# A change to a kernel

A Trainium2 kernel in raw Bass. Each change is traced through the code before it is run; then its result is given, and at the end why.

## The inputs

From the reference program:

~~~python
kernel_name = 'mk_vit_tower_postln_d2_tok_img768_r4_0d3096'
~~~

The reference program's inputs, by name, type and shape:

~~~text
x: float32 [64, 96, 96, 3]
L0_tok_W_proj: float32 [768, 192]
L0_tok_b_proj: float32 [192]
L0_tok_pos_table: float32 [36, 192]
L0_attn_W_Q: float32 [12, 192, 64]
L0_attn_b_Q: float32 [12, 64]
L0_attn_W_K: float32 [12, 192, 64]
L0_attn_b_K: float32 [12, 64]
L0_attn_W_V: float32 [12, 192, 64]
L0_attn_b_V: float32 [12, 64]
L0_attn_W_O: float32 [12, 64, 192]
L0_attn_b_O: float32 [192]
L0_ffn_gumbel_weights: float32 [3]
L0_ffn_n1l_g: float32 [192]
L0_ffn_n1l_b: float32 [192]
L0_ffn_n1s_g: float32 [192]
L0_ffn_n1s_b: float32 [192]
L0_ffn_w_qkv: float32 [192, 576]
L0_ffn_w_proj: float32 [192, 192]
L0_ffn_b_proj: float32 [192]
L0_ffn_n2l_g: float32 [192]
L0_ffn_n2l_b: float32 [192]
L0_ffn_n2s_g: float32 [192]
L0_ffn_n2s_b: float32 [192]
L0_ffn_w_fc1: float32 [192, 768]
L0_ffn_b_fc1: float32 [768]
L0_ffn_w_fc2: float32 [768, 192]
L0_ffn_b_fc2: float32 [192]
L1_attn_w_qkv: float32 [576, 192]
L1_attn_b_qkv: float32 [576]
L1_attn_w_proj: float32 [192, 192]
L1_attn_b_proj: float32 [192]
L1_ffn_router_w: float32 [192, 8]
L1_ffn_w_gate: float32 [8, 192, 192]
L1_ffn_w_up: float32 [8, 192, 192]
L1_ffn_w_down: float32 [8, 192, 192]
L1_ffn_ws_gate: float32 [192, 768]
L1_ffn_ws_up: float32 [192, 768]
L1_ffn_ws_down: float32 [768, 192]
L1_ffn_sg_w: float32 [192, 1]
L1_ffn_sg_b: float32 [1]
~~~

## The kernel

This version passes the check below. Parts that the changes do not touch are left out, as marked.

~~~python
from contextlib import ExitStack
import numpy as np
import concourse.bass as bass
import concourse.mybir as mybir
F32 = mybir.dt.float32
F32R = mybir.dt.float32r
U32 = mybir.dt.uint32
ALU = mybir.AluOpType
ACT = mybir.ActivationFunctionType
AX = mybir.AxisListType
P = 128
IMAGES, SIDE, PATCH = 64, 96, 16
SEQ = (SIDE // PATCH) ** 2
# ... lines 14 to 17 left out
HEADS = 12
# ... lines 19 to 23 left out
UNIT = 2 * SEQ
UNITS = 4
TILE = 96
TILES = 3
WIDE = UNITS * UNIT
HB = HEADS // 2
# ... lines 30 to 62 left out
def rows(v, p):
    return v.rearrange("(a n) -> a n", a=1).to_broadcast([p, v.shape[0]])
# ... lines 65 to 77 left out
            self._made[name] = self._nc.alloc_semaphore(name=f"{self._prefix}_{name}")
        return self._made[name]
def attention_stage(nc, psum, ident, neg_half, name, src, dst, n_iter, dh, hb_rows, w_q, w_k, w_v,
                    bias_hk, q_bias, k_bias, q_scale, parts, postnorm, side=None):
    share = n_iter // len(parts)
    prenorm = parts[0][2] is not None
    heads_per_chunk = P // hb_rows
    chunks = HEADS // heads_per_chunk
    v_banks = 2 if dh == 64 else 1
    v_cols = HEADS * dh // v_banks
    with Sems(nc, name) as S, ExitStack() as ctx:
        def sb(nm, shape, dt=F32):
            return ctx.enter_context(nc.sbuf_tensor(f"{name}_{nm}", shape, dt))
        x_tok = sb("x_tok", [TILE, TILES, D])
        res_tok = sb("res_tok", [TILE, TILES, D])
        residual = sb("residual", [TILE, TILES, D])
        y = sb("y", [TILE, TILES, D])
        xs = SplitX(sb, "x", WIDE)
        q = [sb(f"q{c}", [P, WIDE]) for c in range(chunks)]
        k_diag = sb("k_diag", [P, chunks, UNITS, heads_per_chunk, UNIT])
        v = [sb(f"v{s}", [UNIT, HEADS, hb_rows]) for s in range(UNITS)]
        prob = [sb(f"prob{s}", [UNIT, HEADS, UNIT]) for s in range(UNITS)]
        row_max = [sb(f"row_max{s}", [UNIT, HEADS]) for s in range(UNITS)]
# ... lines 101 to 108 stand in the diff
        var_eps = sb("var_eps", [TILE, TILES])
        rstd = sb("rstd", [TILE, TILES])
        if prenorm:
            x_hat = sb("x_hat", [TILE, TILES, D])
            x_aff_a, x_aff_b = sb("x_aff_a", [P, WIDE]), sb("x_aff_b", [DB, WIDE])
            pre_stats = sb("pre_stats", [TILE, TILES, 6])
            pre_mv = sb("pre_mv", [TILE, TILES, 2])
            pre_var = sb("pre_var", [TILE, TILES])
            pre_rstd = sb("pre_rstd", [TILE, TILES])
        def bank(b):
# ... lines 119 to 125 stand in the diff
        qk_bank = [c % 2 for c in range(chunks)] + [(1 - last_q, 7, last_q)[n % 3] for n in range(chunks)]
        before = [max((d for d in range(c) if qk_bank[d] == qk_bank[c]), default=None)
                  for c in range(2 * chunks)]
        block = ctx.enter_context(nc.Block())
        @block.sync
        def _(sp):
            def load_x(i):
                sp.wait_ge(S["x_hat_ready" if prenorm else "x_transposed"], i)
                sp.dma_start(x_tok[:, :, :], src(i)).then_inc(S["x_loaded"], 16)
            def load_residual(i):
                sp.wait_ge(S["residual_ready"], i)
                sp.dma_start(res_tok[:, :, :], src(i)).then_inc(S["res_loaded"], 16)
            def store(i):
                sp.wait_ge(S["y_ready" if postnorm else "attn_added"], TILES * i + TILES)
                sp.dma_start(dst(i), y[:, :, :]).then_inc(S["y_stored"], 16)
            sp.dma_start(x_tok[:, :, :], src(0)).then_inc(S["x_loaded"], 16)
            sp.dma_start(res_tok[:, :, :], src(0)).then_inc(S["res_loaded"], 16)
            load_x(1)
            if side:
                side.load_start(sp)
            def step(i):
                if side:
                    side.load_step(sp, i)
                if not isinstance(i, int) or i < n_iter - 2:
                    load_x(i + 2)
                if not isinstance(i, int) or i < n_iter - 1:
                    load_residual(i + 1)
                store(i)
            with sp.Fori(0, n_iter - 2) as i:
                step(i)
            step(n_iter - 2)
            step(n_iter - 1)
            sp.wait_ge(S["y_stored"], 16 * n_iter)
        @block.gpsimd
        def _(pool):
            nc.gpsimd.memset(k_diag[:, :, :, :, :].rearrange("p c s j t -> p (c s j t)"), 0.0
                             ).then_inc(S["keys_cleared"], 1)
            if dh < hb_rows:
                for s in range(UNITS):
                    nc.gpsimd.memset(v[s][:, :, dh:hb_rows], 1.0).then_inc(S["values_padded"], 1)
            def shift(i, s):
                for b in range(2):
                    pool.wait_ge(S["max_done"], 2 * (UNITS * i + s) + b + 1)
                    hs = slice(b * HB, (b + 1) * HB)
                    nc.gpsimd.tensor_tensor(prob[s][:, hs, :], prob[s][:, hs, :],
# ... lines 171 to 176 stand in the diff
                pool.wait_ge(S["attn_added"], TILES * i)
                nc.gpsimd.tensor_tensor(residual[:, :, :], res_tok[:, :, :],
                                        out_bias.rearrange("p (a n) -> p a n", a=1)
                                        .to_broadcast([TILE, TILES, D]), ALU.add
                                        ).then_inc(S["residual_ready"], 1)
            def pre_pow(i):
                pool.wait_ge(S["pre_var_ready"], i + 1)
                nc.gpsimd.tensor_tensor(pre_rstd[:, :], pre_var[:, :],
                                        neg_half[0:TILE, 0:TILES], ALU.pow
                                        ).then_inc(S["pre_rstd_ready"], 1)
            def out_pow(i, t):
                if postnorm:
                    pool.wait_ge(S["var_ready"], TILES * i + t + 1)
# ... lines 190 to 205 stand in the diff
                pre_pow(0)
                pre_pow(1)
            if side:
# ... lines 209 to 214 stand in the diff
                    body(i, part, False, True)
            body(n_iter - 2, part, False, False)
            body(n_iter - 1, part, True, False)
        @block.tensor
        def _(pe):
            def transpose_x(i):
                pe.wait_ge(S["x_loaded"], 16 * i + 16)
                if prenorm:
                    pe.wait_ge(S["x_hat_ready"], i + 1)
                pe.wait_ge(S["v_evacuated"], UNITS * i)
                tok = x_hat if prenorm else x_tok
                for t in range(TILES):
                    nc.tensor.transpose(bank(0)[:, t * TILE:(t + 1) * TILE], tok[:, t, 0:P],
                                        ident[0:TILE, 0:TILE])
                    last = nc.tensor.transpose(bank(1)[0:DB, t * TILE:(t + 1) * TILE], tok[:, t, P:D],
                                               ident[0:TILE, 0:TILE])
                last.then_inc(S["x_transposed"], 1)
            def project_qk(i, c0, c1):
                for c in range(c0, c1):
                    if c == 0:
                        pe.wait_ge(S["x_split"], i + 1)
                    elif before[c] is not None:
# ... lines 237 to 244 stand in the diff
                                ).then_inc(S["qk_done"], 1)
            def scores(i, s):
                if s == 0:
                    pe.wait_ge(S["qk_evacuated"], 2 * chunks * (i + 1))
                    pe.wait_ge(S["k_half_evacuated"], chunks * (i + 1))
                toks = slice(s * UNIT, (s + 1) * UNIT)
                pe.wait_ge(S["scores_biased"], 2 * (UNITS * i + s))
                for b in range(2):
                    for c in range(chunks):
                        h0 = max(c * heads_per_chunk, b * HB)
                        h1 = min((c + 1) * heads_per_chunk, (b + 1) * HB)
                        if h0 < h1:
                            j0, j1 = h0 - c * heads_per_chunk, h1 - c * heads_per_chunk
                            last = nc.tensor.matmul(scores_bank(2 + b)[:, h0 - b * HB:h1 - b * HB, :],
                                                    q[c][:, toks], k_diag[:, c, s, j0:j1, :],
                                                    start=True, stop=True)
                    last.then_inc(S["scores_done"], 1)
            def values(i, s):
                pe.wait_ge(S["v_evacuated"], UNITS * i + s)
                toks = slice(s * UNIT, (s + 1) * UNIT)
                for b in range(v_banks):
                    last = x_by_weight(nc, bank(b)[0:UNIT, 0:v_cols], xs, toks, w_v,
                                       slice(b * v_cols, (b + 1) * v_cols))
# ... lines 268 to 281 stand in the diff
                    pe.wait_ge(S["attn_added"], TILES * i + 1)
                for h in range(HEADS):
                    if h % HB == 0:
                        pe.wait_ge(S["prob_t_evacuated"], 2 * (UNITS * i + s) + h // HB + 1)
                    c, r = h // heads_per_chunk, (h % heads_per_chunk) * hb_rows
# ... lines 287 to 305 stand in the diff
                last.then_inc(S["out_done"], 1)
            def body(i, part, last):
                for s in range(2):
                    scores(i, s + 2)
                    transpose_prob(i, s)
                    values(i, s + 2)
# ... lines 312 to 323 stand in the diff
                transpose_prob(i, 3)
                if not last:
# ... lines 326 to 332 stand in the diff
                if not last:
                    values(i + 1, 1)
                project_out(i, 2, part)
            if dh < hb_rows:
                pe.wait_ge(S["values_padded"], UNITS)
            transpose_x(0)
            project_qk(0, 0, 2 * chunks)
            for s in range(2):
                scores(0, s)
                values(0, s)
            for part in range(len(parts)):
                end = (part + 1) * share
                last = end == n_iter
                with pe.Fori(part * share, end - last) as i:
                    body(i, part, False)
            body(n_iter - 1, part, True)
        @block.scalar
        def _(act):
            def round_x(i, part):
                act.wait_ge(S["x_transposed"], i + 1)
                if prenorm:
                    ga, gb, ba, bb = parts[part][2]
                    nc.scalar.activation(x_aff_a[:, :], bank(0)[:, 0:WIDE], ACT.Identity, bias=ba, scale=ga
                                         ).then_inc(S["x_affine"], 1)
                    nc.scalar.activation(x_aff_b[:, :], bank(1)[0:DB, 0:WIDE], ACT.Identity, bias=bb,
                                         scale=gb).then_inc(S["x_affine"], 1)
                    act.wait_ge(S["x_affine"], 2 * i + 2)
                    nc.scalar.activation(xs.a_hi[:, :], x_aff_a[:, :], ACT.Copy).then_inc(S["x_rounded"], 1)
                    nc.scalar.activation(xs.b[0:DB, :], x_aff_b[:, :], ACT.Copy).then_inc(S["x_rounded"], 1)
                else:
                    nc.scalar.activation(xs.a_hi[:, :], bank(0)[:, 0:WIDE], ACT.Copy
                                         ).then_inc(S["x_rounded"], 1)
                    nc.scalar.activation(xs.b[0:DB, :], bank(1)[0:DB, 0:WIDE], ACT.Copy
                                         ).then_inc(S["x_rounded"], 1)
            def copy_chunk(out, rows_, b, bias, n, scale):
                in_ = bank(b)[rows_, 0:WIDE]
                if len(out.shape) == 3:
                    in_ = in_.rearrange("p (s t) -> p s t", s=UNITS)
                if bias is None:
                    return nc.scalar.activation(out, in_, ACT.Copy, scale=scale)
                return nc.scalar.activation(out, in_, ACT.Identity, bias=bias[rows_, n:n + 1], scale=scale)
            def copy_qk(i, c0, c1):
                for c in range(c0, c1):
                    act.wait_ge(S["qk_done"], 2 * chunks * i + c + 1)
                    if c < chunks:
                        ins = copy_chunk(q[c][:, :], slice(0, P), qk_bank[c], q_bias, c, q_scale)
                    else:
                        n = c - chunks
                        for j in range(heads_per_chunk // 2):
                            rows_ = slice(j * hb_rows, (j + 1) * hb_rows)
                            ins = copy_chunk(k_diag[rows_, n, :, j, :], rows_, qk_bank[c], k_bias, n, 1.0)
                    ins.then_inc(S["qk_evacuated"], 1)
            def copy_v(i, s):
                act.wait_ge(S["v_done"], UNITS * i + s + 1)
                src_ = psum[0:UNIT, 0:v_banks * BANK].rearrange("p (b n) -> p b n", b=v_banks)[
                    :, :, 0:v_cols].rearrange("p b (h e) -> p b h e", e=dh)
                out = v[s][:, :, :].rearrange("p (b h) e -> p b h e", b=v_banks)[:, :, :, 0:dh]
                nc.scalar.activation(out, src_, ACT.Copy).then_inc(S["v_evacuated"], 1)
            def exponentiate(i, s):
                for b in range(2):
                    act.wait_ge(S["shifted"], 2 * (UNITS * i + s) + b + 1)
                    part = prob[s][:, b * HB:(b + 1) * HB, :]
                    nc.scalar.activation(part, part, ACT.Exp).then_inc(S["exp_done"], 1)
            def copy_prob_t(i, s):
                for b in range(2):
# ... lines 398 to 438 stand in the diff
            act.wait_ge(S["keys_cleared"], 1)
            copy_qk(0, 0, 2 * chunks)
            copy_v(0, 0)
            copy_v(0, 1)
            exponentiate(0, 0)
            for part in range(len(parts)):
                with act.Fori(max(0, part * share - 1), (part + 1) * share - 1) as i:
                    body(i, part, False)
            body(n_iter - 1, None, True)
        @block.vector
        def _(dve):
            def pre_stat(i):
                dve.wait_ge(S["x_loaded"], 16 * i + 16)
                for t in range(TILES):
                    nc.vector.bn_stats(pre_stats[:, t, :], x_tok[:, t, :]).then_inc(S["pre_stats_ready"], 1)
                for t in range(TILES):
                    wait_apart(dve, S["pre_stats_ready"], TILES * i + t + 1)
                    nc.vector.bn_aggr(pre_mv[:, t, :], pre_stats[:, t, :]).then_inc(S["pre_mv_ready"], 1)
                dve.wait_ge(S["pre_mv_ready"], TILES * (i + 1))
                nc.vector.tensor_scalar(pre_var[:, :], pre_mv[:, :, 1], EPS, None, ALU.add
                                        ).then_inc(S["pre_var_ready"], 1)
            def pre_norm(i):
                dve.wait_ge(S["pre_rstd_ready"], i + 1)
                dve.wait_ge(S["x_transposed"], i)
                for t in range(TILES):
                    last = nc.vector.tensor_scalar(x_hat[:, t, :], x_tok[:, t, :], pre_mv[:, t, 0:1],
                                                   pre_rstd[:, t:t + 1], ALU.subtract, ALU.mult)
                last.then_inc(S["x_hat_ready"], 1)
            def copy_k(i):
                for n in range(chunks):
                    c = chunks + n
                    dve.wait_ge(S["qk_done"], 2 * chunks * i + c + 1)
                    for j in range(heads_per_chunk // 2, heads_per_chunk):
                        rows_ = slice(j * hb_rows, (j + 1) * hb_rows)
                        in_ = bank(qk_bank[c])[rows_, 0:WIDE].rearrange("p (s t) -> p s t", s=UNITS)
# ... lines 474 to 477 left out
                                                          k_bias[rows_, n:n + 1], None, ALU.add)
                    ins.then_inc(S["k_half_evacuated"], 1)
            def split_x(i):
                a_ps, b_ps = bank(0)[:, 0:WIDE], bank(1)[0:DB, 0:WIDE]
                dve.wait_ge(S["x_rounded"], 2 * i + 2)
                if prenorm:
                    a_ps, b_ps = x_aff_a[:, :], x_aff_b[:, :]
                nc.vector.tensor_tensor(xs.a_lo[:, :], a_ps, xs.a_hi[:, :].bitcast(F32), ALU.subtract)
                nc.vector.tensor_tensor(xs.b[DB:P, :], b_ps, xs.b[0:DB, :].bitcast(F32), ALU.subtract
                                        ).then_inc(S["x_split"], 1)
            def softmax(i, s):
                u = UNITS * i + s
                pr, mx = prob[s], row_max[s]
                for b in range(2):
                    hs = slice(b * HB, (b + 1) * HB)
                    dve.wait_ge(S["scores_done"], 2 * u + b + 1)
                    nc.vector.tensor_tensor(pr[:, hs, :], scores_bank(2 + b), bias_hk[:, hs, :], ALU.add
                                            ).then_inc(S["scores_biased"], 1)
                for b in range(2):
                    hs = slice(b * HB, (b + 1) * HB)
                    dve.wait_ge(S["scores_biased"], 2 * u + b + 1)
                    nc.vector.tensor_reduce(mx[:, hs], pr[:, hs, :], axis=AX.X, op=ALU.max
                                            ).then_inc(S["max_done"], 1)
            def sum_up(i, s):
                u = UNITS * i + s
                dve.wait_ge(S["exp_done"], 2 * u + 2)
# ... lines 504 to 515 stand in the diff
                if t == 0:
                    dve.wait_ge(S["y_stored"], 16 * i)
                nc.vector.tensor_tensor(y[:, t, :], out_bank(t), residual[:, t, :], ALU.add
                                        ).then_inc(S["attn_added"], 1)
                if not postnorm:
                    return
                n = TILES * i + t + 1
                dve.wait_ge(S["attn_added"], n)
                nc.vector.bn_stats(stats[:, t, :], y[:, t, :]).then_inc(S["stats_ready"], 1)
                wait_apart(dve, S["stats_ready"], n)
                nc.vector.bn_aggr(mean_var[:, t, :], stats[:, t, :]).then_inc(S["mean_ready"], 1)
                dve.wait_ge(S["mean_ready"], n)
                nc.vector.tensor_scalar(var_eps[:, t:t + 1], mean_var[:, t, 1:2], EPS, None, ALU.add
                                        ).then_inc(S["var_ready"], 1)
            def post_norm(i, t):
                if not postnorm:
                    return
                dve.wait_ge(S["rstd_ready"], TILES * i + t + 1)
# ... lines 534 to 564 stand in the diff
                pre_stat(0)
                pre_norm(0)
            split_x(0)
            dve.wait_ge(S["keys_cleared"], 1)
            copy_k(0)
            if prenorm:
                pre_stat(1)
                pre_norm(1)
            softmax(0, 0)
            softmax(0, 1)
            sum_up(0, 0)
            with dve.Fori(0, n_iter - 2) as i:
                body(i, False, True)
            body(n_iter - 2, False, False)
            body(n_iter - 1, True, False)
def mlp_stage(nc, psum, ident, neg_half, name, h_src, x_src, dst, n_iter, w_up, b_up, parts):
    chunks = HID // P
    share = n_iter // len(parts)
    per_iter = [chunks * len(branches) for branches, _, _ in parts]
    def before(part, j):
        return share * sum(per_iter[:part]) + per_iter[part] * j
    def over_iterations(eng, body):
        for part in range(len(parts)):
# ... lines 588 to 590 left out
    with Sems(nc, name) as S, ExitStack() as ctx:
        def sb(nm, shape, dt=F32):
            return ctx.enter_context(nc.sbuf_tensor(f"{name}_{nm}", shape, dt))
# ... lines 594 to 602 left out
        def bank(b):
            return psum[:, b * BANK:(b + 1) * BANK]
# ... lines 605 to 623 left out
        def _(pool):
# ... lines 625 to 628 left out
            def make_residual(i, part):
# ... lines 630 to 636 left out
                nc.gpsimd.tensor_tensor(residual[:, :, :], res_part[:, :, :],
                                        out_bias.rearrange("p (a n) -> p a n", a=1)
                                        .to_broadcast([MT, 3, D]), ALU.add
# ... lines 640 to 654 left out
        def _(pe):
            def transpose_x(i):
                pe.wait_ge(S["x_hat_ready"], i + 1)
                for t in range(3):
                    nc.tensor.transpose(bank(6)[:, t * MT:(t + 1) * MT], x_hat[:, t, 0:P], ident[:, :])
                    last = nc.tensor.transpose(bank(7)[0:DB, t * MT:(t + 1) * MT], x_hat[:, t, P:D],
                                               ident[:, :])
                last.then_inc(S["x_transposed"], 1)
            def up(part, j, br):
                i, first = part * share + j, before(part, j)
                kept = parts[part][0][br][0]
                for c in range(chunks):
# ... lines 667 to 670 left out
                    elif n >= 3:
                        pe.wait_ge(S["gelu_done"], first + n - 2)
                    out, cols = bank(n % 3)[:, 0:MW], slice(c * P, (c + 1) * P)
                    if kept == D:
                        ins = weight_by_x(nc, out, w_up, cols, xs, slice(0, MW))
                    else:
                        ins = weight_by_x_head(nc, out, w_up, cols, xs, slice(0, MW), kept)
                    ins.then_inc(S["up_done"], 1)
            def down(part, j, br):
# ... lines 680 to 685 left out
                for t in range(3):
                    for c in range(chunks):
                        if t == 0:
                            pe.wait_ge(S["gelu_done"], first + br * chunks + c + 1)
                        last = nc.tensor.matmul(bank(3 + t)[:, 0:w.shape[2]],
# ... lines 691 to 706 left out
        def _(act):
            def round_x(part, j):
                act.wait_ge(S["x_transposed"], part * share + j + 1)
                ga, gb, ba, bb = parts[part][2]
                nc.scalar.activation(xs.a_hi[:, :], bank(6)[:, 0:MW], ACT.Identity, bias=ba, scale=ga
                                     ).then_inc(S["x_rounded"], 1)
                nc.scalar.activation(xs.b[0:DB, :], bank(7)[0:DB, 0:MW], ACT.Identity, bias=bb, scale=gb
                                     ).then_inc(S["x_rounded"], 1)
            def gelu(part, j):
                for n in range(per_iter[part]):
                    act.wait_ge(S["up_done"], before(part, j) + n + 1)
                    c = n % chunks
                    nc.scalar.activation(hid[(n // chunks) % 2][:, c, :], bank(n % 3)[:, 0:MW], ACT.Gelu,
# ... lines 720 to 727 left out
        def _(dve):
            def pre_norm(i):
# ... lines 730 to 740 left out
                for t in range(3):
                    last = nc.vector.tensor_scalar(x_hat[:, t, :], x_tok[:, t, :], pre_mv[:, t, 0:1],
                                                   pre_rstd[:, t:t + 1], ALU.subtract, ALU.mult)
                last.then_inc(S["x_hat_ready"], 1)
            def split_x(part, j):
# ... lines 746 to 748 left out
                nc.vector.tensor_scalar(x_aff_a[:, :], bank(6)[:, 0:MW], ga, ba, ALU.mult, ALU.add
                                        ).then_inc(S["x_affine"], 1)
                nc.vector.tensor_scalar(x_aff_b[:, :], bank(7)[0:DB, 0:MW], gb, bb, ALU.mult, ALU.add
# ... lines 752 to 757 left out
            def add_residual(i, t):
# ... lines 759 to 763 left out
                nc.vector.tensor_tensor(y[:, t, :], bank(3 + t)[:, 0:D], residual[:, t, :], ALU.add
# ... lines 765 to 772 left out
            def post_norm(i, t):
                dve.wait_ge(S["rstd_ready"], 3 * i + t + 1)
                nc.vector.tensor_scalar(y[:, t, :], y[:, t, :], mean_var[:, t, 0:1], rstd[:, t:t + 1],
                                        ALU.subtract, ALU.mult).then_inc(S["y_ready"], 1)
# ... lines 777 to 790 left out
def moe_stage(nc, psum, ident, neg_half, name, src, dst, n_iter, w_gu, w_router, sg_bias, w_dn_shared,
# ... lines 792 to 801 left out
    with Sems(nc, name) as S, ExitStack() as ctx:
        def sb(nm, shape, dt=F32):
            return ctx.enter_context(nc.sbuf_tensor(f"{name}_{nm}", shape, dt))
# ... lines 805 to 822 left out
        def bank(b):
            return psum[:, b * BANK:(b + 1) * BANK]
        def down_ps(n):
            return bank(4 + n % 2)[:, 0:D]
# ... lines 827 to 849 left out
        def _(pe):
            def transpose_x(i):
                pe.wait_ge(S["h_loaded"], 16 * i + 16)
                pe.wait_ge(S["logits_copied"], i)
                for t in range(3):
                    nc.tensor.transpose(bank(6)[:, t * MT:(t + 1) * MT], h_tok[:, t, 0:P], ident[:, :])
                    last = nc.tensor.transpose(bank(7)[0:DB, t * MT:(t + 1) * MT], h_tok[:, t, P:D],
                                               ident[:, :])
                last.then_inc(S["x_transposed"], 1)
            def route(i):
                pe.wait_ge(S["x_split"], i + 1)
                for t in range(3):
                    last = x_by_weight(nc, bank(6)[:, t * 10:t * 10 + 10], xs, slice(t * MT, (t + 1) * MT),
                                       w_router, slice(0, 10))
                last.then_inc(S["logits_done"], 1)
            def gate_up(i, gr):
                first, count = groups[gr]
                for c in range(first, first + count):
# ... lines 868 to 874 left out
                    weight_by_x(nc, bank(b)[:, 0:MW], w_gu, slice(gate_col(c), gate_col(c) + P), xs,
                                slice(0, MW)).then_inc(S["gate_done"], 1)
                    weight_by_x(nc, bank(b + 1)[:, 0:MW], w_gu, slice(up_col(c), up_col(c) + P), xs,
                                slice(0, MW)).then_inc(S["up_done"], 1)
# ... lines 879 to 917 left out
        def _(act):
            def round_x(i):
                act.wait_ge(S["x_transposed"], i + 1)
                nc.scalar.activation(xs.a_hi[:, :], bank(6)[:, 0:MW], ACT.Copy).then_inc(S["x_rounded"], 1)
                nc.scalar.activation(xs.b[0:DB, :], bank(7)[0:DB, 0:MW], ACT.Copy
# ... lines 923 to 927 left out
            def silus(i):
                for c in range(total):
# ... lines 930 to 932 left out
                    nc.scalar.activation(silu[c % 2][:, :], bank(2 * (c % 2))[:, 0:MW], ACT.Silu
# ... lines 934 to 942 left out
        def _(dve):
            def split_x(i):
                dve.wait_ge(S["x_rounded"], 2 * i + 2)
                nc.vector.tensor_tensor(xs.a_lo[:, :], bank(6)[:, 0:MW], xs.a_hi[:, :].bitcast(F32),
                                        ALU.subtract)
                nc.vector.tensor_tensor(xs.b[DB:P, :], bank(7)[0:DB, 0:MW], xs.b[0:DB, :].bitcast(F32),
                                        ALU.subtract).then_inc(S["x_split"], 1)
            def top_two(i):
                dve.wait_ge(S["logits_done"], i + 1)
                nc.vector.tensor_copy(logits[:, :, :], bank(6)[:, 0:30].rearrange("p (t n) -> p t n", t=3)
# ... lines 953 to 966 left out
            def sigmoids(i):
                dve.wait_ge(S["tanh_ready"], i + 1)
                nc.vector.tensor_scalar(plus[:, :, :], tanh[:, :, :], 0.5, 0.5, ALU.mult, ALU.add
                                        ).then_inc(S["sigmoids_ready"], 1)
                nc.vector.tensor_scalar(minus[:, :, :], tanh[:, :, :], -0.5, 0.5, ALU.mult, ALU.add
# ... lines 972 to 974 left out
                nc.vector.tensor_tensor(gate1[:, :], plus[:, 0, :], minus[:, 1, :], ALU.mult
                                        ).then_inc(S["gates_ready"], 1)
                nc.vector.tensor_tensor(gate2[:, :], minus[:, 0, :], minus[:, 1, :], ALU.mult
                                        ).then_inc(S["gates_ready"], 1)
            def coefficients(i):
                dve.wait_ge(S["gates_ready"], 3 * i + 3)
                dve.wait_ge(S["index_f_ready"], i + 1)
                for t in range(3):
                    nc.vector.tensor_scalar(coef1[:, t, :], iota8, index_f[:, t, 0:1], gate1[:, t:t + 1],
                                            ALU.is_equal, ALU.mult).then_inc(S["coef_parts_ready"], 1)
                    nc.vector.tensor_scalar(coef[:, t, :], iota8, index_f[:, t, 1:2], gate2[:, t:t + 1],
                                            ALU.is_equal, ALU.mult).then_inc(S["coef_parts_ready"], 1)
# ... lines 987 to 990 left out
            def multiply_chunk(i, gr, c):
                dve.wait_ge(S["silu_done"], total * i + c + 1)
                dve.wait_ge(S["up_done"], total * i + c + 1)
                nc.vector.tensor_tensor(hid(gr)[:, c - groups[gr][0], :], bank(2 * (c % 2) + 1)[:, 0:MW],
                                        silu[c % 2][:, :], ALU.mult).then_inc(S["hid_ready"], 1)
# ... lines 996 to 999 left out
            def combine(i, gr):
                for e in ([0] if gr == 0 else [2 * gr - 1, 2 * gr]):
                    for t in range(3):
# ... lines 1003 to 1007 left out
                        ins = nc.vector.scalar_tensor_tensor(
                            out=acc[:, t, :], in0=down_ps(n), scalar=scalar,
                            in1=(h_tok if e == 0 else acc)[:, t, :], op0=ALU.mult, op1=ALU.add)
# ... lines 1011 to 1021 left out
            def normalise(i):
                dve.wait_ge(S["y_stored"], 16 * i)
                dve.wait_ge(S["rstd_ready"], i + 1)
                for t in range(3):
                    nc.vector.tensor_scalar(y[:, t, :], acc[:, t, :], mean_var[:, t, 0:1], rstd[:, t:t + 1],
                                            ALU.subtract, ALU.mult).then_inc(S["y_ready"], 1)
# ... lines 1028 to 1032 left out
            def body(i, last):
# ... lines 1034 to 1044 left out
                if last:
                    output_stats(i)
                    normalise(i)
                else:
                    shared_chunks(i + 1, [lambda: output_stats(i), lambda: top_two(i + 1),
                                          lambda: normalise(i), lambda: sigmoids(i + 1),
# ... lines 1051 to 1082 left out
def round_one(nc, eng, S, stage_a, stage_b, jobs, j):
# ... lines 1084 to 1087 left out
    for stage, view in ((stage_a, 0), (stage_b, 2)):
        for first, count, views, width in parts:
            last = nc.scalar.activation(views[view], part_views(stage[j % 2], first, count, width),
                                        ACT.Copy)
        last.then_inc(S["weight_hi_done"], 1)
def embed_stage(nc, psum, name, patches_t, w_tok, w_tok_dram, pos_rows, b_rows, dst, jobs,
                prepare):
    n_iter, chunks = TOK // WIDE, PATCH_K // P
    with Sems(nc, name) as S, ExitStack() as ctx:
        def sb(nm, shape, dt=F32):
            return ctx.enter_context(nc.sbuf_tensor(f"{name}_{nm}", shape, dt))
# ... lines 1099 to 1148 left out
        def _(dve):
            dve.wait_ge(S["pos_loaded"], 32)
            nc.vector.tensor_tensor(pos_b[:, :, :], pos[:, :, :],
                                    b_tok[:, :].rearrange("p (a n) -> p a n", a=1)
                                    .to_broadcast([TILE, TILES, D]), ALU.add
# ... lines 1154 to 1185 left out
class MoeWeights:
# ... lines 1187 to 1197 left out
    def load_start(self, sp):
        w_dn_shared, ws_down, w_dn, w_down, w_dn_mid = self.down
        chunks = w_down.rearrange("(c p) n -> c p n", p=P)
# ... lines 1201 to 1204 left out
        for k in range(EXPERTS // 2):
            for half in range(2):
                rows_ = slice(half * DB, (half + 1) * DB)
# ... lines 1208 to 1222 left out
    def round_step(self, act, i):
        nc, w, cols = self.nc, self.w_gu, bass.ds(i * self.n, self.n)
        act.wait_ge(self.raw_loaded, 48 * i + 48)
        nc.scalar.activation(w.a_hi[:, cols], self.raw_a[:, :], ACT.Copy).then_inc(self.rounded, 1)
        nc.scalar.activation(w.b_hi[:, cols], self.raw_b[:, :], ACT.Copy).then_inc(self.rounded, 1)
# ... lines 1228 to 1235 left out
def build(nc, x, tok_w, tok_b, pos, wq1, wk1, wv1, w_qkv2, w_fc1, w_fc2, w_qkv3, columns_dram,
# ... lines 1237 to 1243 left out
    with top:
        def sb(nm, shape, dt=F32):
            return top.enter_context(nc.sbuf_tensor(nm, shape, dt))
        psum = top.enter_context(nc.psum_tensor("psum", [P, 8 * BANK], F32))
        ident = sb("ident", [P, P])
# ... lines 1249 to 1257 left out
        bias3 = sb("bias3", [UNIT, HEADS, UNIT])
# ... lines 1259 to 1261 left out
        with ExitStack() as early:
# ... lines 1263 to 1266 left out
            bias1, bias2 = (esb(f"bias{n}", [UNIT, HEADS, UNIT]) for n in (1, 2))
# ... lines 1268 to 1284 left out
            def prepare(S, ssb):
                distance = ssb("distance", [UNIT, UNIT])
                distance_neg = ssb("distance_neg", [UNIT, UNIT])
# ... lines 1288 to 1297 left out
                def gpsimd(pool):
# ... lines 1299 to 1305 left out
                    nc.gpsimd.memset(ident[:, :], 0.0).then_inc(S["const_ready"], 1)
# ... lines 1307 to 1309 left out
                    nc.gpsimd.iota(distance[:, :], pattern=[[1, UNIT]], base=0, channel_multiplier=-1,
# ... lines 1311 to 1314 left out
                    nc.gpsimd.affine_select(out=ident[:, :], in_=ident[:, :], compare_op=ALU.not_equal,
                                            fill=1.0, base=0, pattern=[[-1, P]], channel_multiplier=1
                                            ).then_inc(S["const_ready"], 1)
                    nc.gpsimd.affine_select(out=bias1[:, :, :], in_=bias1[:, :, :], compare_op=ALU.is_ge,
                                            fill=NEG, base=0, pattern=[[0, HEADS], [-1, UNIT]],
                                            channel_multiplier=1).then_inc(S["bias1_causal"], 1)
                    nc.gpsimd.tensor_scalar(distance_neg[:, :], distance[:, :], -1.0, None, ALU.mult
# ... lines 1322 to 1325 left out
                    for t in (bias1, bias2, bias3):
                        first, second = t[:, :, 0:SEQ], t[:, :, SEQ:UNIT]
                        nc.gpsimd.affine_select(out=first, in_=first, compare_op=ALU.is_ge, fill=NEG,
                                                base=SEQ - 1, pattern=[[0, HEADS], [0, SEQ]],
                                                channel_multiplier=-1).then_inc(S["bias_ready"], 1)
                        nc.gpsimd.affine_select(out=second, in_=second, compare_op=ALU.is_ge, fill=NEG,
                                                base=-SEQ, pattern=[[0, HEADS], [0, SEQ]],
                                                channel_multiplier=1).then_inc(S["bias_ready"], 1)
                def tensor(pe):
                    pe.wait_ge(S["small_loaded"], 16 * len(loads))
                    for c in range(6):
                        last = nc.tensor.matmul(psum[0:TILE, 6 * BANK:6 * BANK + D],
                                                bv_cols1[:, c:c + 1].to_broadcast([P, TILE]), w_o1[:, c, :],
                                                start=(c == 0), stop=(c == 5))
                    last.then_inc(S["value_bias_done"], 1)
                    for c in range(3):
                        last = nc.tensor.matmul(psum[0:TILE, 7 * BANK:7 * BANK + D],
                                                bv_cols3[:, c:c + 1].to_broadcast([P, TILE]),
                                                w_o3[:, c, :], start=(c == 0), stop=(c == 2))
                    last.then_inc(S["value_bias_done"], 1)
                def vector_start(dve):
# ... lines 1347 to 1350 left out
                    for hh in range(HEADS):
                        slope = float(np.float32(2.0 ** (-8.0 / HEADS)) ** np.float32(hh + 1))
                        last = nc.vector.tensor_scalar(bias3[:, hh, :], distance[:, :], -slope, None,
                                                       ALU.mult)
                    last.then_inc(S["slopes_applied"], 1)
                def vector_middle(dve):
                    dve.wait_ge(S["small_loaded"], 16 * len(loads))
                    nc.vector.tensor_scalar(q_bias1[:, :], q_bias1[:, :], 1.0 / 8, None, ALU.mult)
                    nc.vector.tensor_scalar(q_bias3[:, :], q_bias3[:, :], 1.0 / 4, None, ALU.mult)
# ... lines 1360 to 1363 left out
                    inc(nc.vector.tensor_scalar(w_o2s[:, :, :], w_o2[:, :, :], g[:, 0:1], None, ALU.mult))
                    inc(nc.vector.tensor_scalar(out_bias2s[:, :], out_bias2[:, :], g[0:TILE, 0:1], None,
                                                ALU.mult))
                    inc(nc.vector.tensor_scalar(b_dn2s[:, :], b_dn2[:, :], g[:, 0:1], None, ALU.mult))
                    n = 3
                    for i, kept in ((1, D // 2), (2, D // 3)):
                        dve.wait_ge(S_w, n)
                        full, tail = divmod(HEADS // (i + 1), 4)
# ... lines 1372 to 1375 left out
                        for whole, part, p in pairs:
                            inc(nc.vector.scalar_tensor_tensor(
                                out=part[0:p, 0:kept], in0=whole[0:p, 0:kept], scalar=g[0:p, i:i + 1],
                                in1=part[0:p, 0:kept], op0=ALU.mult, op1=ALU.add))
                            n += 1
                    for i in range(3):
                        nc.vector.tensor_scalar(w_dn2s[i][:, :, :], w_dn2[:, :, 0:D // (i + 1)],
                                                g[:, i:i + 1], None, ALU.mult)
# ... lines 1384 to 1394 left out
            attention_stage(nc, psum, ident, neg_half, "attn1", tiles(h[0], TILE), tiles(h[1], TILE),
# ... lines 1396 to 1400 left out
            attention_stage(nc, psum, ident, neg_half, "attn2", tiles(h[1], TILE), tiles(x1, TILE),
# ... lines 1402 to 1405 left out
            mlp_stage(nc, psum, ident, neg_half, "mlp", tiles(h[1], MT), tiles(x1, MT),
# ... lines 1407 to 1412 left out
        attention_stage(nc, psum, ident, neg_half, "attn3", tiles(h[2], TILE), tiles(h[3], TILE),
                        TOK // WIDE, 16, 32, w_q3, w_k3, w_v3, bias3, q_bias3, k_bias3, 1 / 4,
                        [(w_o3, out_bias3, None)], True, side)
        moe_stage(nc, psum, ident, neg_half, "moe", tiles(h[3], MT), tiles(out, MT), TOK // MW, w_gu,
                  w_router, sg_bias[:, :], w_dn_shared, w_dn, w_dn_mid, iota8[:, :])
def kernel(x, L0_tok_W_proj, L0_tok_b_proj, L0_tok_pos_table, L0_attn_W_Q, L0_attn_b_Q, L0_attn_W_K,
# ... lines 1419 to 1426 left out
    def flat(w):
# ... lines 1428 to 1432 left out
    def spread(v):
        v = np.asarray(v)
        out = np.zeros((HEADS, 32) + v.shape[1:], v.dtype)
        out[:, 0:16] = v.reshape((HEADS, 16) + v.shape[1:])
        return out.reshape((HEADS * 32 // P, P) + v.shape[1:])
# ... lines 1438 to 1440 left out
    host = {
# ... lines 1442 to 1445 left out
        "wq1": flat(L0_attn_W_Q), "wk1": flat(L0_attn_W_K), "wv1": flat(L0_attn_W_V),
# ... lines 1447 to 1456 left out
        "w_gu_dram": np.concatenate([np.asarray(L1_ffn_ws_gate), np.asarray(L1_ffn_ws_up),
                                     flat(L1_ffn_w_gate), flat(L1_ffn_w_up)], axis=1),
# ... lines 1459 to 1473 left out
~~~

## The check

Each version is built for the chip and then run in the instruction-level simulator with its race detector on. The run must end, and the outputs must be finite and agree with the reference within bounds. A version can fail by a data race, a semaphore race, a deadlock, NaN or inf, wrong values, a read of memory that it has not written, or a refusal by the build. The simulator fills memory that was never written with NaN and refuses most reads of bytes that still belong to an earlier tile.

## Change 1, to the kernel above

~~~diff
--- before.py
+++ after.py
@@ -101,8 +101,6 @@
         prob_t = sb("prob_t", [UNIT, HEADS, UNIT])
         row_sum = sb("row_sum", [UNIT, HEADS])
         sum_recip = [sb(f"sum_recip{p}", [UNIT, HEADS]) for p in range(2)]
-        recip_wide = [sb(f"recip_wide{p}", [UNIT, HEADS, hb_rows]) for p in range(2)]
-        recip_t = sb("recip_t", [P, chunks, UNIT])
         z_t = sb("z_t", [P, chunks, WIDE])
         stats = sb("stats", [TILE, TILES, 6])
         mean_var = sb("mean_var", [TILE, TILES, 2])
@@ -119,7 +117,7 @@
             return psum[:, b * BANK:(b + 1) * BANK]
         def scores_bank(b, p=UNIT):
             return bank(b)[0:p, 0:HB * UNIT].rearrange("p (h k) -> p h k", h=HB)
-        z_ps, recip_ps = (bank(b)[:, 0:chunks * UNIT].rearrange("p (c t) -> p c t", t=UNIT) for b in (6, 7))
+        z_ps = bank(6)[:, 0:chunks * UNIT].rearrange("p (c t) -> p c t", t=UNIT)
         def out_bank(t):
             return bank(7 if t == 1 else 6)[0:TILE, 0:D]
         last_q = (chunks - 1) % 2
@@ -171,6 +169,14 @@
                                             row_max[s][:, hs].rearrange("p (h a) -> p h a", a=1)
                                             .to_broadcast([UNIT, HB, UNIT]), ALU.subtract
                                             ).then_inc(S["shifted"], 1)
+            def normalise(i, s):
+                pool.wait_ge(S["recip_ready"], UNITS * i + s + 1)
+                for b in range(2):
+                    hs = slice(b * HB, (b + 1) * HB)
+                    nc.gpsimd.tensor_tensor(prob[s][:, hs, :], prob[s][:, hs, :],
+                                            sum_recip[s % 2][:, hs].rearrange("p (h a) -> p h a", a=1)
+                                            .to_broadcast([UNIT, HB, UNIT]), ALU.mult
+                                            ).then_inc(S["prob_normalised"], 1)
             def make_residual(i, part):
                 out_bias = parts[part][1]
                 pool.wait_ge(S["res_loaded"], 16 * i + 16)
@@ -190,16 +196,20 @@
                     nc.gpsimd.tensor_tensor(rstd[:, t:t + 1], var_eps[:, t:t + 1],
                                             neg_half[0:TILE, 0:1], ALU.pow).then_inc(S["rstd_ready"], 1)
             def body(i, part, last, ahead):
+                normalise(i, 1)
                 shift(i, 2)
                 make_residual(i, part)
+                normalise(i, 2)
                 shift(i, 3)
                 if prenorm and ahead:
                     pre_pow(i + 2)
+                normalise(i, 3)
                 if side:
                     side.split_step(pool, i)
                 if not last:
                     shift(i + 1, 0)
                     shift(i + 1, 1)
+                    normalise(i + 1, 0)
                 for t in range(TILES):
                     out_pow(i, t)
             if prenorm:
@@ -209,6 +219,7 @@
                 side.split_start(pool)
             shift(0, 0)
             shift(0, 1)
+            normalise(0, 0)
             for part in range(len(parts)):
                 end = (part + 1) * share
                 with pool.Fori(part * share, end - 2 * (end == n_iter)) as i:
@@ -237,8 +248,6 @@
                         pe.wait_ge(S["qk_evacuated"], 2 * chunks * i + before[c] + 1)
                         if before[c] >= chunks:
                             pe.wait_ge(S["k_half_evacuated"], chunks * i + before[c] + 1 - chunks)
-                    elif qk_bank[c] == 7 and not (isinstance(i, int) and i == 0):
-                        pe.wait_ge(S["recip_copied"], UNITS * i - 1)
                     w = w_q if c < chunks else w_k
                     at = (c % chunks) * P
                     weight_by_x(nc, bank(qk_bank[c])[:, 0:WIDE], w, slice(at, at + P), xs, slice(0, WIDE)
@@ -268,14 +277,14 @@
                 last.then_inc(S["v_done"], 1)
             def transpose_prob(i, s):
                 for b in range(2):
-                    pe.wait_ge(S["exp_done"], 2 * (UNITS * i + s) + b + 1)
+                    pe.wait_ge(S["prob_normalised"], 2 * (UNITS * i + s) + b + 1)
                     for hh in range(HB):
                         last = nc.tensor.transpose(scores_bank(4 + b)[:, hh, :],
                                                    prob[s][:, b * HB + hh, :], ident[0:UNIT, 0:UNIT])
                     last.then_inc(S["prob_transposed"], 1)
             def mix_values(i, s):
                 pe.wait_ge(S["v_evacuated"], UNITS * i + s + 1)
-                pe.wait_ge(S["z_normalised"], UNITS * i + s)
+                pe.wait_ge(S["z_copied"], UNITS * i + s)
                 if s == 0:
                     pe.wait_ge(S["attn_added"], TILES * i)
                 elif s == 3:
@@ -287,19 +296,9 @@
                     last = nc.tensor.matmul(z_ps[r:r + hb_rows, c, :], v[s][:, h, :], prob_t[:, h, :],
                                             start=True, stop=True)
                 last.then_inc(S["values_mixed"], 1)
-            def turn_recip(i, s):
-                pe.wait_ge(S["recip_spread"], UNITS * i + s + 1)
-                pe.wait_ge(S["recip_copied"], UNITS * i + s)
-                flat = recip_wide[s % 2][:, :, :].rearrange("p h r -> p (h r)")
-                for c in range(chunks):
-                    last = nc.tensor.matmul(recip_ps[:, c, :], flat[:, c * P:(c + 1) * P],
-                                            ident[0:UNIT, 0:UNIT], start=True, stop=True)
-                last.then_inc(S["recip_turned"], 1)
             def project_out(i, t, part):
                 w_o = parts[part][0]
-                pe.wait_ge(S["z_normalised"], UNITS * i + (4 if t == 2 else 3))
-                if t == 1:
-                    pe.wait_ge(S["recip_copied"], UNITS * i + 4)
+                pe.wait_ge(S["z_copied"], UNITS * i + (4 if t == 2 else 3))
                 for c in range(chunks):
                     last = nc.tensor.matmul(out_bank(t), z_t[:, c, t * TILE:(t + 1) * TILE], w_o[:, c, :],
                                             start=(c == 0), stop=(c == chunks - 1))
@@ -312,12 +311,10 @@
                     mix_values(i, s)
                     if s == 1 and not last:
                         transpose_x(i + 1)
-                    turn_recip(i, s)
                 transpose_prob(i, 2)
                 if not last:
                     project_qk(i + 1, 0, chunks)
                 mix_values(i, 2)
-                turn_recip(i, 2)
                 if not last:
                     project_qk(i + 1, chunks, 2 * chunks)
                 project_out(i, 0, part)
@@ -326,7 +323,6 @@
                     scores(i + 1, 0)
                     values(i + 1, 0)
                 mix_values(i, 3)
-                turn_recip(i, 3)
                 if not last:
                     scores(i + 1, 1)
                 project_out(i, 1, part)
@@ -398,41 +394,24 @@
                     act.wait_ge(S["prob_transposed"], 2 * (UNITS * i + s) + b + 1)
                     nc.scalar.activation(prob_t[:, b * HB:(b + 1) * HB, :], scores_bank(4 + b), ACT.Copy
                                          ).then_inc(S["prob_t_evacuated"], 1)
-            def spread_recip(i, s):
-                act.wait_ge(S["recip_ready"], UNITS * i + s + 1)
-                nc.scalar.activation(recip_wide[s % 2][:, :, :],
-                                     sum_recip[s % 2][:, :].rearrange("p (h a) -> p h a", a=1)
-                                     .to_broadcast([UNIT, HEADS, hb_rows]), ACT.Copy
-                                     ).then_inc(S["recip_spread"], 1)
-            def copy_recip(i, s):
-                act.wait_ge(S["recip_turned"], UNITS * i + s + 1)
-                act.wait_ge(S["z_normalised"], UNITS * i + s)
-                nc.scalar.activation(recip_t[:, :, :], recip_ps, ACT.Copy).then_inc(S["recip_copied"], 1)
             def body(i, next_part, last):
                 for s in range(2):
+                    exponentiate(i, s + 1)
                     copy_prob_t(i, s)
-                    spread_recip(i, s)
                     copy_v(i, s + 2)
-                    exponentiate(i, s + 1)
                     if s == 1 and not last:
                         round_x(i + 1, next_part)
-                    copy_recip(i, s)
+                exponentiate(i, 3)
                 copy_prob_t(i, 2)
                 if not last:
                     copy_qk(i + 1, 0, chunks)
-                spread_recip(i, 2)
-                exponentiate(i, 3)
-                copy_recip(i, 2)
                 if side:
                     side.round_step(act, i)
                 if not last:
                     copy_qk(i + 1, chunks, 2 * chunks)
                 copy_prob_t(i, 3)
-                spread_recip(i, 3)
                 if not last:
                     copy_v(i + 1, 0)
-                copy_recip(i, 3)
-                if not last:
                     exponentiate(i + 1, 0)
                     copy_v(i + 1, 1)
             round_x(0, 0)
@@ -504,12 +483,12 @@
                 nc.vector.tensor_reduce(row_sum[:, :], prob[s][:, :, :], axis=AX.X, op=ALU.add
                                         ).then_inc(S["sum_ready"], 1)
                 dve.wait_ge(S["sum_ready"], u + 1)
+                if not (isinstance(i, int) and u == 0):
+                    dve.wait_ge(S["prob_normalised"], 2 * u - 2)
                 nc.vector.reciprocal(sum_recip[s % 2][:, :], row_sum[:, :]).then_inc(S["recip_ready"], 1)
-            def normalise_z(i, s):
+            def copy_z(i, s):
                 dve.wait_ge(S["values_mixed"], UNITS * i + s + 1)
-                dve.wait_ge(S["recip_copied"], UNITS * i + s + 1)
-                nc.vector.tensor_tensor(z_t[:, :, s * UNIT:(s + 1) * UNIT], z_ps, recip_t[:, :, :], ALU.mult
-                                        ).then_inc(S["z_normalised"], 1)
+                nc.vector.tensor_copy(z_t[:, :, s * UNIT:(s + 1) * UNIT], z_ps).then_inc(S["z_copied"], 1)
             def add_residual(i, t):
                 dve.wait_ge(S["out_done"], TILES * i + t + 1)
                 dve.wait_ge(S["residual_ready"], i + 1)
@@ -534,31 +513,30 @@
                 nc.vector.tensor_scalar(y[:, t, :], y[:, t, :], mean_var[:, t, 0:1], rstd[:, t:t + 1],
                                         ALU.subtract, ALU.mult).then_inc(S["y_ready"], 1)
             def body(i, last, ahead):
+                sum_up(i, 1)
                 softmax(i, 2)
-                normalise_z(i, 0)
-                sum_up(i, 1)
+                copy_z(i, 0)
+                sum_up(i, 2)
                 softmax(i, 3)
                 if not last:
                     split_x(i + 1)
-                normalise_z(i, 1)
-                sum_up(i, 2)
+                copy_z(i, 1)
+                sum_up(i, 3)
                 if prenorm and ahead:
                     pre_stat(i + 2)
                     pre_norm(i + 2)
-                normalise_z(i, 2)
+                copy_z(i, 2)
                 if not last:
                     copy_k(i + 1)
-                sum_up(i, 3)
                 add_residual(i, 0)
                 if not last:
                     softmax(i + 1, 0)
-                normalise_z(i, 3)
+                copy_z(i, 3)
                 if not last:
                     softmax(i + 1, 1)
+                    sum_up(i + 1, 0)
                 add_residual(i, 1)
                 add_residual(i, 2)
-                if not last:
-                    sum_up(i + 1, 0)
                 for t in range(TILES):
                     post_norm(i, t)
             if prenorm:
~~~

### Trace

1. Hunks in order:
   - 101: `recip_wide` and `recip_t` are dropped; only SBUF is freed.
   - 119: `recip_ps` (bank 7) is dropped; `z_ps` stays in bank 6.
   - 171, 190, 209: Pool gains `normalise`, which multiplies `prob[s]` in place by `sum_recip[s % 2]` and increments `prob_normalised` twice per unit.
   - 237: the bank 7 wait on `recip_copied` in `project_qk` goes.
   - 268, 287, 312, 326: PE waits become `prob_normalised` and `z_copied`; `turn_recip` goes.
   - 398: `spread_recip` and `copy_recip` go; the ACT order is new.
   - 504, 534: `sum_up` gains a wait, `copy_z` replaces `normalise_z`, and the DVE order is new.

2. Arithmetic. Formerly z was (exp·v) times the reciprocal; now (exp times the reciprocal)·v. The factor is per query row and head, and `prob[s]` is [UNIT query, HEADS, key] before the transpose, so broadcasting `sum_recip[:, hs]` over keys is the right axis. For dh=16, the pad columns of `v` hold 1.0; pad rows of z were sum·recip = 1 and are still 1. Every row of `z_ps` is written: rows r = 0, 64 for hb_rows 64, or 0, 32, 64, 96 for 32.

3. Legality. `normalise` on GpSimd touches only SBUF, with the operand form of `shift`. `copy_z` is a VectorE fp32 read of PSUM into SBUF with equal shapes [P, chunks, 72]. Both operations are allowed. `z_t` and `prob` keep fp32, so matmul dtypes do not move.

4. Does anything read `prob` too early or overwrite it too soon? `sum_up` reads `prob` after `exp_done` 2u+2; the reciprocal waits `sum_ready` u+1; `recip_ready` u+1 releases `normalise`. So exp and the reduction precede the in-place write. `transpose_prob` waits `prob_normalised` 2u+b+1, and Pool issues units 0, 1, 2, 3, then the next 0, in counting order. The next `softmax(i+1, s)` write waits on `scores_done`, whose scores PE issues after `transpose_prob(i, s)`; matmuls complete in program order by the Trainium skill's TensorE page. Closed.

5. Is `sum_recip` overwritten under Pool? Slot s%2 was last read by unit u-2, whose two increments bring `prob_normalised` to 2(u-1) = 2u-2, exactly the new wait. u=1 gives 0; u=2 gives 2; unit 4 gives 6, covering unit 2. u=0 is skipped by `isinstance(i, int) and u == 0`. In a loop, `sum_up(i + 1, 0)` has u≥4.

6. `row_sum` is single. Its next reduction follows an earlier reciprocal that reads it. For unit 2, `exp_done` depends on `shift(i, 2)`, which Pool issues after `normalise(i, 1)`, thus after `recip_ready` of unit 1. Units 3 and next 0 likewise follow `normalise` 2 and 3. For unit 1, `shift(0, 1)` precedes `normalise(0, 0)`, so no semaphore covers reciprocal 0 against reduction 1. Is that a race? It is a write after a read on one engine: the skill's PSUM page gives VectorE a strict FIFO, and its VectorE page warns of stale same-engine reads after a write, not of this direction. The reduction streams its input before it emits a result, behind the earlier reader. The write-after-write pair is ordered by `sum_ready`. The residual risk is how the detector treats this one pair; it appears benign.

7. Bank 7 after removing the `recip_copied` wait. Its users are now `project_qk` and `out_bank(1)`. `project_qk(i+1)` in body i could overwrite out(i-1, 1) before DVE reads it; `mix_values(i, 0)`, earlier on PE, waits `attn_added` 3i, which covers it. In the other direction, `project_out(i, 1)` could overwrite a QK chunk; `scores(i+1, 0)`, earlier on PE, waits `qk_evacuated` 2·chunks·(i+2) and `k_half_evacuated` chunks·(i+2). In the last body no new QK exists. Closed, which also settles the dropped `t == 1` wait.

8. Bank 6. `mix_values(u)` waits `z_copied` u, so the prior copy is done. `project_out(i, 0)` waits 4i+3 (units 0..2), `mix_values(i, 3)` waits `attn_added` 3i+1, and `project_out(i, 2)` waits 4i+4. Token tiles 0:96 and 96:192 lie in units 0..2; 192:288 needs units 2 and 3. `copy_z(i+1, 0)` waits on a mix issued after all three projections of i, so `z_t` is free.

9. Banks 4 and 5 and `prob_t`. `transpose_prob(u)` follows `mix_values(u-1)` on PE, which waited both `prob_t_evacuated` halves. `copy_prob_t(u)` waits a transpose issued after that mix. Closed.

10. Deadlock, prologue and body 0:
    - Prologue: DVE softmax 0, softmax 1, sum 0; ACT exp 0; Pool shift 0, shift 1, normalise 0. Sum 0 needs exp 0, which needs shift 0. This runs.
    - ACT exp 1 has shift 1; DVE sum 1 runs; Pool normalise 1 then shift 2, for which PE scores 2 and DVE softmax 2 are free.
    - PE transpose 0 has normalise 0; ACT `copy_prob_t` 0 and `copy_v` 2 follow; mix 0, then `copy_z` 0.
    - ACT exp 2 releases sum 2; scores 3 needs softmax 2; softmax 3 follows. Pool's `make_residual` needs `attn_added` 3i, already met.
    - Transpose 1, mix 1 and `transpose_x(i+1)` need `copy_v` 3, which ACT issues before `round_x`. DVE `split_x` then passes, and `copy_z` 1.

11. Second half. Pool normalise 2 and shift 3 precede `pre_pow(i+2)`; ACT exp 3 then lets DVE sum 3 finish before `pre_stat(i+2)`, so Pool's `pre_pow` is fed and normalise 3 follows. PE: transpose 2, first QK half, and mix 2 needing `copy_z` 1; `copy_z` 2 precedes `copy_k`, which feeds the second QK half. Transpose 3 has normalise 3. Scores of the next 0 need QK evacuation, which ACT and DVE's `copy_k` supply; DVE add 0, softmax next 0, `copy_z` 3, softmax next 1 match PE mix 3 and scores next 1. ACT exp next 0 needs shift next 0 and values next 0, both earlier. DVE sum next 0 needs that exp and normalise 2. Pool normalise next 0 follows shift next 1. Then add 1, add 2, `out_pow`, `post_norm`. No cycle.

12. The middle and last trips. The middle repeats with offsets 4i and 3i. In the last body `last` drops next-unit work on all engines alike: ACT's merged `if not last` skips `copy_v(i+1, 0)`, exp and `copy_v(i+1, 1)`; Pool and DVE skip theirs. Normalise units 1..3 of n-1 remain, with unit 0 done in the previous body. Counts balance.

13. Side work. `side.split_step` now follows normalise 3; `round_step` on ACT follows exp 3 and the first QK copies, none needing Pool beyond shift 3. The bodies of `load_step` and `split_step` are left out, but their relative placement introduces no printed cycle.

14. Forecast. The riskiest new access is Pool's in-place write to `prob`, closed by `recip_ready` before it and `prob_normalised` after it. The reused `sum_recip` slot closes by 2u-2, and bank 7 by `attn_added` and the QK evacuation waits. The only loose pair is the same-engine `row_sum` rewrite of step 6, expected to be safe by FIFO order. The version should pass.

Verdict before the run: it passes the check (chance of passing: 85 in 100).

### Result

The version failed with a data race.

~~~text
RaceCondition: Single-core race (core 0)
WRITE(attn1_row_sum) without proper synchronization with prior op READ(attn1_row_sum) which is DVE instruction #73, but this WRITE is only synchronized with DVE instructions through #72.
Prior Instruction I-1664 : DVE Reciprocal wait:S[attn1_sum_ready]>=1 out=[dt.float32@attn1_sum_recip0_set:[[12, 72], [1, 12]]] in=[dt.float32@attn1_row_sum_set:[[12, 72], [1, 12]]]  update:S[attn1_recip_ready]++1
Current Instruction I-1679 : DVE TensorReduce wait:S[attn1_exp_done]>=R[DVE_tmp_1676] out=[dt.float32@attn1_row_sum_set:[[12, 72], [1, 12]]] in=[dt.float32@attn1_prob1_set:[[864, 72], [72, 12], [1, 72]]] op=AluOpType.add axis=AxisListType.X  update:S[attn1_sum_ready]++1
~~~

## Trying a fix

Step 6 named this pair but called it benign. I-1664 is unit 0's reciprocal, DVE instruction #73; I-1679 is unit 1's `tensor_reduce`, synchronized only through #72. Queue order does not satisfy the detector: each reduction needs the preceding reciprocal's completion, hence `recip_ready` at least `u`.

~~~diff
--- before.py
+++ after.py
@@ -480,4 +480,5 @@
             def sum_up(i, s):
                 u = UNITS * i + s
+                dve.wait_ge(S["recip_ready"], u)
                 dve.wait_ge(S["exp_done"], 2 * u + 2)
                 nc.vector.tensor_reduce(row_sum[:, :], prob[s][:, :, :], axis=AX.X, op=ALU.add
~~~

Before unit u's reduction exactly u reciprocals have been issued, so `recip_ready` u means that all of them finished reading `row_sum`. The count is 0 for the first unit and needs no other engine, so it adds no deadlock. No memory is added. The remaining risk is a second race hidden behind this one; the `sum_recip`, bank 6 and bank 7 chains hold on recount, and side work rests on left-out lines. Chance of passing: 90 in 100.

The patched version passed the check.

The run confirms that the added `recip_ready` wait clears the reported race and that no other fault fails the check; the patched version was not run on a chip. It is a real order and cures the fault. Units 2, 3 and the next 0 were already ordered through Pool. All of change 1 stays, and no further place needs mending.

## Why change 1 failed

Under this checker, program order on DVE does not order a write after an earlier read; the message shows that rule. The Trainium skill gives VectorE a strict FIFO, which is queue order, and whether a chip would come to harm is unclear (not run). Before the change, `normalise_z(i, 0)` stood ahead of `sum_up(i, 1)`, and its wait on `recip_copied` led back through `recip_turned` and `recip_spread` to `recip_ready`.

The trace in hindsight. Step 6 went wrong after finding the exact pair. It wrote "no semaphore covers reciprocal 0 against reduction 1", then closed the pair with "strict FIFO" and an account of streaming. Issue order was taken for completion order, and a warning about reads after writes was taken as leave for the opposite direction. Step 14 repeated this.

The printed code gave the warning: `recip_ready` had no wait on DVE, while the same function guards its neighbouring same-engine pair with `dve.wait_ge(S["sum_ready"], u + 1)`. Step 7 followed the dropped `recip_copied` waits only on PE, not the one in `normalise_z`. A slip beside the cause is in step 10: of the three operations that it says need `copy_v` 3, only `transpose_x(i+1)` does. `mix_values(i, 1)` waits `v_evacuated` for units through 1, and `transpose_prob(i, 1)` waits only `prob_normalised`.

Step 6 also stopped at units 1, 2, 3 and the next 0. Unit 5 lacks the path through Pool too, because `shift(i + 1, 1)` precedes `normalise(i + 1, 0)`. With `postnorm` true, `add_residual(i, 1)` and `add_residual(i, 2)` wait on DVE results issued after that reciprocal, and `post_norm` waits on `rstd_ready`, which Pool raises after `normalise(i + 1, 0)`. With `postnorm` false, neither cover exists. The patched version closes that case too, since its wait stands in `sum_up` for every unit; no run showed the gap by itself.

To carry over. When a change removes a chain of waits through other engines and reorders one engine's work, check each single buffer that engine reads and then rewrites: under this checker a same-engine write after read on DVE needs a semaphore path from the completion of the reader, or of a later compute instruction on that engine, or an explicit drain between the two, not just queue order.
